# A change to a kernel

A Trainium2 kernel in raw Bass. Each change is traced through the code before it is run; then its result is given, and at the end why.

## The inputs

The reference program's inputs, by name, type and shape:

~~~text
L0_attn_x: float32 [8, 512, 128]
L0_attn_Wq: float32 [128, 128]
L0_attn_bq: float32 [128]
L0_attn_Wdown: float32 [128, 32]
L0_attn_bdown: float32 [32]
L0_attn_Wup: float32 [32, 256]
L0_attn_bup: float32 [256]
L0_attn_Wout: float32 [128, 128]
L0_attn_bout: float32 [128]
L0_ffn_ln1_weight: float32 [128]
L0_ffn_ln1_bias: float32 [128]
L0_ffn_ln2_weight: float32 [128]
L0_ffn_ln2_bias: float32 [128]
L0_ffn_qkv_weight: float32 [192, 128]
L0_ffn_proj_weight: float32 [128, 128]
L0_ffn_router_weight: float32 [128, 8]
L0_ffn_moe_w1: float32 [8, 128, 256]
L0_ffn_moe_w2: float32 [8, 256, 128]
~~~

## The kernel

This version passes the check below. Parts that the changes do not touch are left out, as marked.

~~~python
from contextlib import ExitStack
import numpy as np
import concourse.bass as bass
from concourse import mybir
F32 = mybir.dt.float32
BF16 = mybir.dt.bfloat16
U32 = mybir.dt.uint32
ALU = mybir.AluOpType
ACT = mybir.ActivationFunctionType
AX_X = mybir.AxisListType.X
P = 128
S, T, D = 8, 512, 128
TT = T // P
NT = S * TT
H, HD = 16, 8
LAT = 32
G, QH = 4, 4
GW = (QH + 2) * HD
QKV = G * GW
E, FF, TOPK = 8, 256, 2
FH = FF // P
CAP = int(np.ceil(S * T * TOPK / E * 1.25))
CT = CAP // P
SLOTS = E * CAP
HALVES = NT * E // P
EPS = 1e-5
SCALE = float(1.0 / np.sqrt(np.float32(HD)))
NEG = -3.0e38
TURNS = [(kind, int(h), g) for kind, h in ("z0", "z1", "z2", "x0", "z3", "b0", "x1", "b1", "x2", "x3", "b2", "b3") for g in range(2)]
PIECES = [("qkv", h, j) for h in range(TT) for j in reversed(range(S // 2))]
PIECE_BANK, VALUE_BANK, SUM_BANK = 2, 3, 4
# ... lines 32 to 53 stand in the diff
def build(nc, x, wq, bq, wdown, bdown, wupk, wupv, wout, bout, ln1w, ln1b, ln2w, ln2b,
          wqkv, wproj, wrouter, w1, w2, cos, sin, identf, ones1, tri, allones, rev8, ebase, dump, earlier, out):
    slots_d = nc.dram_tensor("slot_rows", (SLOTS + S * T * TOPK, ROW), F32, kind="Internal").ap()
    expert_d = nc.dram_tensor("expert_rows", (SLOTS + TOPK * CAP + FIRST_EMPTY, D), F32, kind="Internal").ap()
    with ExitStack() as ctx:
        def sb(name, shape, dt=F32):
            return ctx.enter_context(nc.sbuf_tensor(name, shape, dt))
        def ps(name, shape, dt=F32):
            return ctx.enter_context(nc.psum_tensor(name, shape, dt))
        def sem(name):
            return ctx.enter_context(nc.semaphore(name))
        def room(of, at, *shape):
            n = int(np.prod(shape))
            names = [f"a{k}" for k in range(len(shape))]
            return of[:, at:at + n].rearrange(f"p ({' '.join(names)}) -> p {' '.join(names)}", **dict(zip(names, shape)))
        first = dict(identf=identf, ln1w=ln1w, wqkv=wqkv, ln1b=ln1b, wrouter=wrouter, ln2w=ln2w)
        later = dict(wdown=wdown, bdown=bdown, wq=wq, bq=bq, wupk=wupk, wupv=wupv, wproj=wproj, ln2b=ln2b,
                     wout=wout, bout=bout.rearrange("(o d) -> o d", o=1), ones1=ones1, rev8=rev8, ebase=ebase, dump=dump, tri=tri, allones=allones, earlier=earlier)
        sizes = dict(identf=[P, P], ln1w=[P, 1], ln1b=[P, 1], wqkv=[P, QKV], wdown=[P, LAT], bdown=[LAT, 1], wq=[P, D], bq=[1, D],
                     wupk=[LAT + 1, D], wupv=[LAT + 1, D], wproj=[P, D],
                     ln2w=[P, 1], ln2b=[P, 1], wrouter=[P, E], wout=[P, D], bout=[1, D], ones1=[1, P], rev8=[P, E], ebase=[P, E],
                     dump=[P, TOPK * NT], tri=[P, P], allones=[P, P], earlier=[P, HALVES * NT * E])
        wx = sb("wx", [P, 4, D])
        parts = dict(wq=wx[:, 0, :], wupk=wx[0:LAT + 1, 1, :], wupv=wx[0:LAT + 1, 2, :], bq=wx[0:1, 3, :])
        C = {n: parts[n] if n in parts else sb("c_" + n, sizes[n], BF16 if n in ("tri", "allones", "earlier") else F32) for n in [*first, *later]}
# ... lines 79 to 85 left out
        block_q = room(rows_all, 0, TT, G, S, QH * HD)
        block_kv = sb("block_kv", [P, TT, S, ZQ - D])
        q_copy = room(block_kv[:].rearrange("p a s c -> p (a s c)"), 0, S, 2 * D)
        z2x = room(rows_all, 0, TT, S, ROW)
        xr = room(rows_all, 0, S, TT, D)
        qkv_h = sb("qkv_h", [P, 3, S, TT * D])
        k_all, v_all = qkv_h[:, 1], qkv_h[:, 2]
        pool_prod = room(qkv_h[:, 0].rearrange("p s c -> p (s c)"), 0, 2, H * H * HD)
        prod = sb("prod", [P, 6 * H * H * HD])
        prodA, prodB, prodC = (room(prod, i * 2 * H * H * HD, 2, H * H * HD) for i in range(3))
        empty = room(prod, 12288 - 2 * CT * ROW, 2, CT, ROW)
        score = sb("score", [P, 2, TT * H * H])
        hmax = sb("hmax", [P, 2, TT * H])
        hsum = sb("hsum", [P, 2, TT * H])
        stat = sb("stat", [P, NT, 6])
        rows_of = "mean spread dev dev_z inv inv_z off off_z dif sq ratio mean2 dev2 inv2 off2".split()
        mom = sb("mom", [P, len(rows_of), NT])
        flat = sb("flat", [P, 8 * CAP])
        zb = room(flat, 0, 2, S, D)
        wpx = room(flat, 10064, PQ)
        zT = room(flat, 2048, 2, S * P)
        bT = room(flat, 4096, S * P)
        block_out = room(flat, 5120, 2, S, D)
        less0, only0 = room(flat, 7168, P), room(flat, 7296, P)
        wqkv_s, router_s = room(flat, 7424, QKV), room(flat, 7616, E)
        spread2, spread2b, wprojT = room(flat, 7680, P), room(flat, 7808, P), room(flat, 7936, P)
        rlog = room(flat, 8064, NT, E)
        rtmp = room(flat, 8320, NT, E)
        xe = room(flat, 0, 2, CT, ROW)
        xeT = room(flat, 2 * CT * ROW, CAP)
        hT = room(flat, 2 * CT * ROW + CAP, FH, CAP)
        ye = room(flat, 2 * CT * ROW + 3 * CAP, 2, CT, D)
        w1_sb = room(flat, 2 * CT * ROW + 5 * CAP, 2, FF)
        w2_sb = room(flat, 2 * CT * ROW + 5 * CAP + 2 * FF, 2, FH, D)
# ... lines 120 to 130 stand in the diff
            return room(prod, (2 * kind + par) * 2 * UNIT, 2, UNIT)[:, :, at:at + (S - t) * QH * HD]
        grid = 2 * S * S * QH
        sc = score[:].rearrange("p l m -> p (l m)")[:, 0:grid].rearrange("p (l m t) -> p l m t", l=2, t=S)
        sc2 = [score[:].rearrange("p l m -> p (l m)")[:, (1 + i) * grid:(2 + i) * grid].rearrange("p (l m t) -> p l m t", l=2, t=S) for i in range(2)]
        ssum = [hsum[:, i, :].rearrange("p (l m) -> p l m", l=2) for i in range(2)]
        logit = sb("logit", [P, NT, E])
        best = sb("best", [P, TOPK, NT])
        onehot = room(flat, 2048, TOPK, NT, E)
        place = room(flat, 2560, NT, E)
        kept = room(flat, 2816, NT, E)
        placed = room(flat, 3072, TOPK, NT, E)
        tmp1 = sb("tmp1", [P, NT])
        slot = sb("slot", [P, TOPK, NT])
        other = sb("other", [P, TOPK, NT])
        gate = sb("gate", [P, TOPK, NT])
        ebase1 = sb("ebase1", [P, E])
        gate_e, to_e, to_at = sb("gate_e", [P, 3, CT]), sb("to_e", [P, 3, CT]), sb("to_at", [P, 3, CT], U32)
# ... lines 148 to 150 left out
        banks = ps("banks", [P, 8 * T])
        bank = [banks[:, i * T:(i + 1) * T] for i in range(8)]
        smax = bank[VALUE_BANK][:, S * G * HD:S * G * HD + 2 * S * QH].rearrange("p (l m) -> p l m", l=2)
        names = """first_in consts_in filled folds_made scaled_made wz_ready wz_kept lat_ready lat_kept wx_ready wx_kept
# ... lines 155 to 159 left out
            q_ready q_read k_ready k_kept v_ready v_read q_copied pool_made pool_read qk_summed own row_diff row_exp pv_made pv_summed ao_done ao_ready aoT_done attn_ready attn_done
            part_ready part_kept told gate_known to_known
            tail_in tail_sum row_sum silu_done gate_done res_done pool_gate pool_res""".split()
        W = {n: sem(n) for n in names}
# ... lines 164 to 168 left out
        def wait_past(eng, name, count):
            if count > 0:
                eng.wait_ge(W[name] if isinstance(name, str) else name, count)
# ... lines 172 to 175 left out
        def mrow(name, h, end=None):
            return mom[:, rows_of.index(name), h * S:(end or h + 1) * S]
        def turn_of(kind, h, g):
            k = TURNS.index((kind, h, g))
            return k + 1, bank[k % 2]
        def piece_of(kind, i, j):
            k = PIECES.index((kind, i, j))
# ... lines 183 to 185 left out
        def bank_free(k):
            return max([i + 1 for i in range(k) if piece_bank(i) == piece_bank(k)], default=0)
# ... lines 188 to 191 left out
        def head_outside(s):
            return s in PE_PV
        def qk_product(eng, dst, s, a, q=None):
            at = slice(a * D, (a + 1) * D)
            if s == PE_SCORES and a < 2:
                return eng.tensor_tensor(dst.rearrange("p (d h g) -> p d h g", h=H, g=H),
                                         bank[Q_BANK[s]][:, at].rearrange("p (h d) -> p d h", d=HD).unsqueeze(3).broadcast_to([P, HD, H, H]),
                                         k_all[:, s, at].rearrange("p (d g) -> p d g", d=HD).unsqueeze(2).broadcast_to([P, HD, H, H]), ALU.mult)
            return eng.tensor_tensor(dst.rearrange("p (h g d) -> p h g d", h=H, g=H),
                                     (bank[Q_BANK[s]][:, at] if q is None else q).rearrange("p (h d) -> p h d", d=HD).unsqueeze(2).broadcast_to([P, H, H, HD]),
                                     k_all[:, s, at].rearrange("p (g d) -> p g d", d=HD).unsqueeze(1).broadcast_to([P, H, H, HD]), ALU.mult)
        def pv_product(eng, s, a):
            p = score[:, s % 2, a * H * H:(a + 1) * H * H].rearrange("p (h g) -> p h g", g=H)
            v = bank[V_BANK[s]][:, a * D:(a + 1) * D]
            if head_outside(s):
                return eng.tensor_tensor(value_pair(s, a // 2)[:, a % 2, :].rearrange("p (h g d) -> p h g d", g=H, h=H),
                                         p.unsqueeze(3).broadcast_to([P, H, H, HD]),
                                         v.rearrange("p (g d) -> p g d", g=H).unsqueeze(1).broadcast_to([P, H, H, HD]), ALU.mult)
            return eng.tensor_tensor(value_pair(s, a // 2)[:, a % 2, :].rearrange("p (h d g) -> p h d g", g=H, h=H),
                                     p.unsqueeze(2).broadcast_to([P, H, HD, H]),
                                     v.rearrange("p (d g) -> p d g", g=H).unsqueeze(1).broadcast_to([P, H, HD, H]), ALU.mult)
        @block.sync
        def _(sp):
# ... lines 215 to 217 left out
            for n, src in first.items():
                sp.dma_start(C[n][:], src).then_inc(W["first_in"], 16)
            for h in range(1, TT):
                load_x(h)
            for n, src in later.items():
                sp.dma_start(C[n][:], src).then_inc(W["consts_in"], 16)
# ... lines 224 to 234 left out
            def load_rows(e):
                for q, (at, n) in enumerate(chunks):
# ... lines 237 to 265 left out
        def _(dve):
# ... lines 267 to 275 left out
            count = {"moments": 0, "route": 0, "own": 0, "q_read": 0, "v_read": 0, "pool_read": 0}
            def link(name, ins):
                ins.then_inc(W[name], 1)
                count[name] += 1
                dve.wait_ge(W[name], count[name])
            def rows_seen(h):
# ... lines 282 to 284 left out
                count["moments"] += 1
            def spreads(h, end, mean, dev, done):
                J = slice(h * S, end * S)
                dve.wait_ge(W["moments"], count["moments"])
# ... lines 289 to 295 left out
            def scales(h, end, nth):
                dve.wait_ge(W["dev_done"], nth)
                at = rows_of.index("inv")
# ... lines 299 to 315 left out
            def fold():
                dve.wait_ge(W["first_in"], n_first)
                V.tensor_scalar(keep[:], C["identf"][:, 0:1], -1.0, 1.0, ALU.mult, ALU.add)
                V.tensor_copy(only0[:, 0:1], C["ln1b"][:])
                V.tensor_scalar(less0, C["identf"][:], C["identf"][:, 0:1], None, ALU.subtract).then_inc(W["folds_made"], 1)
# ... lines 321 to 378 left out
            def residual(h):
# ... lines 380 to 382 left out
                for j, (b, lo, hi) in enumerate(PROJ_GROUPS):
# ... lines 384 to 464 left out
            flat_ne = lambda v: v.rearrange("p k n e -> p k (n e)")
            step(V.tensor_tensor(place, pos, each(ebase1[:], NT), ALU.add))
            step(V.scalar_tensor_tensor(kept, pos, float(CAP), place, ALU.is_lt, ALU.mult))
            step(V.tensor_tensor(flat_ne(placed), flat_ne(onehot), kept.rearrange("p n e -> p (n e)").unsqueeze(1).broadcast_to([P, TOPK, NT * E]), ALU.mult))
            step(V.tensor_reduce(slot[:], placed, AX_X, ALU.add))
            V.scalar_tensor_tensor(told[1], token_row(slot[:, 1], 0, TT), -2.0, less, ALU.mult, ALU.subtract)
            step(V.tensor_scalar(other[:], slot[:], 0.0, None, ALU.is_equal))
            step(V.scalar_tensor_tensor(placed[:, 0, 0:TOPK * NT // E].rearrange("p n e -> p (n e)").rearrange("p (k n) -> p k n", k=TOPK), dump, 1.0, other[:], ALU.add, ALU.mult))
            behind = placed[:, 0, 0:TOPK * NT // E].rearrange("p n e -> p (n e)").rearrange("p (k n) -> p k n", k=TOPK)
            V.scalar_tensor_tensor(scatter_at[:], slot[:], -1.0, behind, ALU.add, ALU.add).then_inc(W["index_done"], 1)
            def own(ins):
                link("own", ins)
            def pairs(s, p):
                dve.wait_ge(W["q_ready"], s + 1)
                dve.wait_ge(W["k_kept"], s + 1)
                if s in POOL_SCORES and p == 1:
                    n = list(POOL_SCORES).index(s)
                    dve.wait_ge(W["pool_made"], n + 1)
                    link("pool_read", V.tensor_reduce(score[:, s % 2, 2 * p * H * H:], pool_prod.rearrange("p l (m d) -> p (l m) d", d=HD), AX_X, ALU.add))
                    return
                wait_past(dve, "own", count["own"])
                for i in range(2):
                    m = qk_product(V, score_pair(s, p)[:, i, :], s, 2 * p + i)
                if (s, p) == (PE_SCORES, 0):
                    m.then_inc(W["q_read"], 1)
                    count["q_read"] += 1
                    return
                link("q_read", m)
                own(V.tensor_reduce(score[:, s % 2, 2 * p * H * H:2 * (p + 1) * H * H], score_pair(s, p).rearrange("p l (m d) -> p (l m) d", d=HD), AX_X, ALU.add))
            rows = lambda v: v.rearrange("p (m g) -> p m g", g=H)
            def differences(s):
                if s == PE_SCORES:
                    half = TT * H // 2
                    parts = [(rows(bank[SCORE_BANK]), slice(0, half)), (rows(score[:, s % 2, half * H:]), slice(half, 2 * half))]
                    dve.wait_ge(W["qk_summed"], 1)
                    for src, at in parts:
                        i = V.tensor_reduce(hmax[:, s % 2, at], src, AX_X, ALU.max)
                    own(i)
                    for src, at in parts:
                        i = V.tensor_tensor(rows(score[:, s % 2, at.start * H:at.stop * H]), src, hmax[:, s % 2, at].unsqueeze(2).broadcast_to([P, half, H]), ALU.subtract)
                    i.then_inc(W["row_diff"], 1)
                    return
                src = rows(score[:, s % 2])
                own(V.tensor_reduce(hmax[:, s % 2], src, AX_X, ALU.max))
                V.tensor_tensor(src, src, hmax[:, s % 2].unsqueeze(2).broadcast_to([P, TT * H, H]), ALU.subtract).then_inc(W["row_diff"], 1)
            def totals(s):
                dve.wait_ge(W["row_exp"], s + 1)
                own(V.tensor_reduce(hsum[:, s % 2], rows(score[:, s % 2]), AX_X, ALU.add))
                own(V.reciprocal(hsum[:, s % 2], hsum[:, s % 2]))
            def values(s, p):
# ... lines 515 to 524 stand in the diff
                    m.then_inc(W["pv_made"], 1)
                    return
                link("v_read", m)
                own(V.tensor_reduce(k_all[:, s, 2 * p * D:2 * (p + 1) * D], value_pair(s, p).rearrange("p l (m g) -> p (l m) g", g=H), AX_X, ALU.add))
            def normalize_last(p):
                at = slice(2 * p * D, 2 * (p + 1) * D)
                V.tensor_tensor(k_all[:, S - 1, at].rearrange("p (m d) -> p m d", d=HD), k_all[:, S - 1, at].rearrange("p (m d) -> p m d", d=HD),
# ... lines 532 to 539 stand in the diff
                                hsum[:, s % 2].unsqueeze(2).broadcast_to([P, TT * H, HD]), ALU.mult).then_inc(W["ao_done"], 1)
            def row_sum(s):
                dve.wait_ge(moe_in[s], 16)
                n = 2 * (s - PE_ROWS)
                V.tensor_tensor(yg[:, s, :, 0, :], yg[:, s, :, 0, :], yg[:, s, :, 1, :], ALU.add).then_inc(W["row_sum"], 1)
                dve.wait_ge(W["row_sum"], n + 1)
                V.tensor_tensor(yg[:, s, :, 0, :], yg[:, s, :, 0, :], xn_all[:, :, s, :], ALU.add).then_inc(W["row_sum"], 1)
            def gated_last(p):
                at = slice(2 * p * D, 2 * (p + 1) * D)
                dve.wait_ge(W["silu_done"], S)
                dve.wait_ge(W["attn_ready"], S + p)
                V.tensor_tensor(v_all[:, S - 1, at], v_all[:, S - 1, at], bank[LAST_OUT[p]][:, 0:2 * D], ALU.mult).then_inc(W["gate_done"], 1)
                dve.wait_ge(W["gate_done"], p + 1)
                dve.wait_ge(W["tail_in"], 16)
                V.tensor_tensor(xr[:, S - 1, 2 * p:2 * p + 2], xr[:, S - 1, 2 * p:2 * p + 2], v_all[:, S - 1, at].rearrange("p (a d) -> p a d", a=2), ALU.add).then_inc(W["res_done"], 1)
            dve.wait_ge(W["zero_out"], 16 * 2 * CT)
            dve.wait_ge(W["zero_rows"], 16 * S)
            pairs(0, 0)
            pairs(0, 1)
            for s in range(S):
                if s < S - 1:
                    differences(s)
# ... lines 562 to 568 stand in the diff
                totals(s)
                values(s, 0)
# ... lines 571 to 576 stand in the diff
                    normalize_last(1)
                    row_sum(s)
                elif s not in PE_PV:
                    normalize(s)
            for p in range(2):
                gated_last(p)
        @block.tensor
        def _(pe):
            M = nc.tensor
            def turn(kind, h, g, src):
                k, dst = turn_of(kind, h, g)
                wait_past(pe, "turn_kept", k - 2)
                for a in range(TT):
                    i = M.transpose(dst[:, a * P:(a + 1) * P], src[:, g * TT + a, :], C["identf"][:])
                i.then_inc(W["turned"], 1)
            pe.wait_ge(W["first_in"], n_first)
            pe.wait_ge(W["filled"], 2)
            pe.wait_ge(W["folds_made"], 1)
            pe.wait_ge(W["scaled_made"], 1)
            M.matmul(bank[5][:, 0:QKV], less0, wqkv_s, start=True, stop=False)
            M.matmul(bank[5][:, 0:QKV], only0, C["wqkv"][:], start=False, stop=True)
            M.matmul(bank[5][:, QKV:ZQ], less0, router_s, start=True, stop=True).then_inc(W["wz_ready"], 1)
# ... lines 599 to 603 left out
            def project_rows(h, pieces):
                for j in pieces:
# ... lines 606 to 608 left out
                    for i in range(2):
                        m = M.matmul(dst[:, i * ZQ:(i + 1) * ZQ], zT[:, h % 2, (2 * j + i) * P:(2 * j + i + 1) * P], wz[:], start=True, stop=True)
# ... lines 611 to 619 left out
            M.matmul(bank[5][0:LAT, 0:D], C["wdown"][:], less0, start=True, stop=True)
            M.transpose(bank[5][:, D:2 * D], C["wproj"][:], C["identf"][:]).then_inc(W["lat_ready"], 1)
            M.matmul(bank[6][:, 0:D], less0, C["wq"][:], start=True, stop=False)
            M.matmul(bank[6][:, 0:D], C["identf"][0:1, :], C["bq"][:], start=False, stop=True)
            pe.wait_ge(W["lat_kept"], 1)
            M.matmul(bank[6][:, D:2 * D], m33[:], C["wupk"][:], start=True, stop=True)
            M.matmul(bank[6][:, 2 * D:3 * D], m33[:], C["wupv"][:], start=True, stop=True).then_inc(W["wx_ready"], 1)
            pe.wait_ge(W["router_made"], 1)
            M.matmul(bank[7][:, 0:E], spread2, C["wrouter"][:], start=True, stop=True)
            M.matmul(bank[7][:, E:2 * E], spread2b, C["wrouter"][:], start=True, stop=True)
            pe.wait_ge(W["turned_w_kept"], 1)
            M.matmul(bank[7][:, 2 * E:3 * E], wprojT, router_s, start=True, stop=True).then_inc(W["router_ready"], 1)
# ... lines 632 to 635 left out
            def value_sums(u):
# ... lines 637 to 641 left out
                for t in range(S):
                    i = M.matmul(total[:, :, t * QH:, :], C["identf"][:], from_key(1, par, t).rearrange("p l (m d) -> p l m d", d=HD),
# ... lines 644 to 649 left out
            def project_block(h):
# ... lines 651 to 655 left out
                for b, lo, hi in PROJ_GROUPS:
                    pe.wait_ge(W["turn_kept"], turn_of("b", h, 0 if hi <= TT else 1)[0])
                    for s in range(lo, hi):
                        i = M.matmul(bank[b][:, (s - lo) * PQ:(s - lo + 1) * PQ], bT[:, s * P:(s + 1) * P], wpx, start=True, stop=True)
                    i.then_inc(W["proj_ready"], 1)
            def project_heads(s, dst, block):
                pe.wait_ge(W["wx_kept"], 1)
                pe.wait_ge(W["turn_kept"], turn_of("x", TT - 1, s // TT)[0])
                for a in range(TT):
                    i = M.matmul(dst[:, a * D:(a + 1) * D], v_all[:, s, a * D:(a + 1) * D], wx[:, block, :], start=True, stop=True)
                return i
            def q_read(s):
                pe.wait_ge(W["q_read"], sum(1 if i in POOL_SCORES else 2 for i in range(s + 1)))
                wait_past(pe, "q_copied", sum(i in POOL_SCORES for i in range(s + 1)))
            def project_q(s):
                earlier = [i for i in range(s) if Q_BANK[i] == Q_BANK[s]]
                if earlier:
                    q_read(earlier[-1])
                elif Q_BANK[s] == PIECE_BANK:
                    pe.wait_ge(W["piece_kept"], len(PIECES))
                elif Q_BANK[s] == VALUE_BANK:
                    pe.wait_ge(W["s_diff"], 2 * TT)
                    pe.wait_ge(W["pv_prod"], 2 * TT)
                else:
                    pe.wait_ge(W["h1_done"], TT)
                    pe.wait_ge(W["proj_read"], TT)
                project_heads(s, bank[Q_BANK[s]], 0).then_inc(W["q_ready"], 1)
            def project_k(s):
                if s == 0:
                    pe.wait_ge(W["h1_done"], TT)
                    pe.wait_ge(W["proj_read"], TT)
                wait_past(pe, "k_kept", s)
                project_heads(s, bank[OUT_BANK], 1).then_inc(W["k_ready"], 1)
            def v_read(s):
                if s in PE_PV:
                    pe.wait_ge(W["pv_made"], 2 * PE_PV.index(s) + 2)
                else:
# ... lines 693 to 705 stand in the diff
            value_sums(0)
            project_rows(2, (1, 0))
            value_sums(1)
            turn_normed(0)
            turn_twice_normed(3)
            turn_block(0)
            value_sums(2)
            project_block(0)
            project_rows(3, (3, 2))
            value_sums(3)
            project_rows(3, (1, 0))
            turn_normed(1)
            turn_block(1)
            value_sums(4)
            project_block(1)
            turn_normed(2)
            value_sums(5)
# ... lines 723 to 736 left out
            for h in range(HALVES):
                i = M.matmul(bank[1][:, h * P:(h + 1) * P], mask[:, h * P:(h + 1) * P], C["allones"][:], start=True, stop=True)
            i.then_inc(W["tot_ready"], 1)
            M.matmul(bank[0][:, 0:NT * E], C["tri"][:], mask, start=True, stop=False)
            pe.wait_ge(W["tot_kept"], 1)
            for h in range(HALVES):
                i = M.matmul(bank[0][:, 0:NT * E], tot16[:, h * P:(h + 1) * P], C["earlier"][:, h * NT * E:(h + 1) * NT * E],
                             start=False, stop=(h == HALVES - 1))
            i.then_inc(W["pos_ready"], 1)
            def expert(e):
                par = e % 2
                def free(k):
                    if PARTS * e + k >= BANKS:
                        pe.wait_ge(W["part_kept"], PARTS * e + k - BANKS + 1)
                    return bank[k % BANKS]
                for q in range(3):
                    dst = free(q)
                    pe.wait_ge(xe_in[3 * par + q], 16 * (e // 2 + 1))
                    for a in range(4 * q, min(4 * q + 4, CT)):
                        i = M.transpose(dst[:, (a % 4) * P:(a % 4 + 1) * P], xe[:, par, a, 2:2 + D], C["identf"][:])
                    i.then_inc(W["part_ready"], 1)
                pe.wait_ge(w_in[par], 32 * (e // 2 + 1))
                for f in range(FH):
                    for m, (at, n) in enumerate(chunks):
                        dst = free(3 + 3 * f + m)
# ... lines 762 to 767 stand in the diff
                    for a in range(4 * q, min(4 * q + 4, CT)):
                        for f in range(FH):
                            i = M.matmul(dst[:, (a % 4) * P:(a % 4 + 1) * P], hT[:, f, a * P:(a + 1) * P],
                                         w2_sb[:, par, f, :], start=(f == 0), stop=(f == FH - 1))
                    i.then_inc(W["part_ready"], 1)
            def sum_scores():
                pe.wait_ge(W["q_read"], 2 * PE_SCORES + 1)
                for d in range(HD):
# ... lines 776 to 798 stand in the diff
                    i = M.matmul(bank[OUT_BANK][:, a * D:(a + 1) * D], aoT[:, a * P:(a + 1) * P], C["wout"][:], start=False, stop=(a == TT - 1))
                i.then_inc(W["attn_ready"], 1)
            def tail_start(s):
                wait_past(pe, "silu_done", s - TAIL_BANKS + 1)
                M.matmul(bank[s % TAIL_BANKS].rearrange("p (a d) -> p a d", a=TT), C["identf"][:], xn_all[:, :, s, :], start=True, stop=False)
            def tail_sum(s):
                pe.wait_ge(moe_in[s], 16)
                for k in range(TOPK):
                    i = M.matmul(bank[s % TAIL_BANKS].rearrange("p (a d) -> p a d", a=TT), C["identf"][:], yg[:, s, :, k, :], start=False, stop=(k == TOPK - 1))
                i.then_inc(W["tail_sum"], 1)
            def last_bias(p):
                M.matmul(bank[LAST_OUT[p]][:, 0:2 * D].rearrange("p (a d) -> p a d", a=2), C["ones1"][:], C["bout"][:].unsqueeze(1).broadcast_to([1, 2, D]), start=True, stop=False)
            def attention_out_last(p):
                pe.wait_ge(W["ao_done"], S + p)
                for a in range(2):
                    i = M.transpose(bank[LAST_TURNED[p]][:, a * P:(a + 1) * P], k_all[:, S - 1, (2 * p + a) * D:(2 * p + a + 1) * D], C["identf"][:])
                i.then_inc(W["ao_ready"], 1)
                pe.wait_ge(W["aoT_done"], S + p)
                for a in range(2):
                    i = M.matmul(bank[LAST_OUT[p]][:, a * D:(a + 1) * D], aoT[:, (2 * p + a) * P:(2 * p + a + 1) * P], C["wout"][:], start=False, stop=(a == 1))
                i.then_inc(W["attn_ready"], 1)
            project_v(1)
            for s in range(1, S):
                project_k(s)
            project_q(2)
            project_q(3)
# ... lines 825 to 849 stand in the diff
                if e == 2:
# ... lines 851 to 875 stand in the diff
        @block.scalar
        def _(act):
            A = nc.scalar
            def twice_normed(h):
                act.wait_ge(W["off_done"], min(h, 1) + 1)
                if h >= 2:
                    act.wait_ge(W["turned"], turn_of("z", h - 2, 1)[0])
                for s in range(S // 2 if h < 2 else S):
                    i = A.activation(zb[:, h % 2, s, 1:], xn_all[:, h, s, 1:], ACT.Identity, bias=mrow("off_z", h)[:, s:s + 1], scale=mrow("inv_z", h)[:, s:s + 1])
                i.then_inc(W["zb_part"], 1)
            def normed(h):
                act.wait_ge(W["zb_part"], h + 1)
                wait_past(act, "zb_done", min(h + 1, 2))
                for s in range(S):
                    i = A.activation(xn_all[:, h, s, :], xn_all[:, h, s, :], ACT.Identity, bias=mrow("off", h)[:, s:s + 1], scale=mrow("inv", h)[:, s:s + 1])
                i.then_inc(W["xn_done"], 1)
            def keep_turned(kind, h, g, dst):
                k, src = turn_of(kind, h, g)
                act.wait_ge(W["turned"], k)
                A.copy(dst[:, g * T:(g + 1) * T], src[:]).then_inc(W["turn_kept"], 1)
# ... lines 896 to 900 left out
            def keep_qkv(h, pieces):
                for j in pieces:
                    k, src = piece_of("qkv", h, j)
                    act.wait_ge(W["piece_ready"], k)
                    two = src[:, 0:2 * ZQ].rearrange("p (a c) -> p a c", a=2)
                    A.copy(block_q[:, h, :, 2 * j:2 * j + 2, :].rearrange("p g a c -> p a g c"), two[:, :, 0:D].rearrange("p a (g c) -> p a g c", g=G))
                    A.copy(block_kv[:, h, 2 * j:2 * j + 2, :], two[:, :, D:]).then_inc(W["piece_kept"], 1)
            def keep_normed(h):
                for g in range(2):
                    k, src = turn_of("x", h, g)
                    act.wait_ge(W["turned"], k)
                    A.activation(v_all[:, g * TT:(g + 1) * TT, h * D:(h + 1) * D], src[:].rearrange("p (s d) -> p s d", s=TT), ACT.Identity,
                                 bias=C["identf"][:, 0:1], scale=keep[:]).then_inc(W["turn_kept"], 1)
# ... lines 914 to 917 left out
            def keep_k(s):
                act.wait_ge(W["k_ready"], s + 1)
                own = 2 if s == PE_SCORES else 0
                if own:
                    A.copy(k_all[:, s, 0:own * D].rearrange("p (a d g) -> p a g d", a=own, d=HD), bank[OUT_BANK][:, 0:own * D].rearrange("p (a g d) -> p a g d", a=own, d=HD))
                A.copy(k_all[:, s, own * D:], bank[OUT_BANK][:, own * D:]).then_inc(W["k_kept"], 1)
            def copy_q(s):
                act.wait_ge(W["q_ready"], s + 1)
                A.copy(q_copy[:, s], bank[Q_BANK[s]][:, 2 * D:]).then_inc(W["q_copied"], 1)
# ... lines 927 to 975 left out
            A.activation(spread2, C["identf"][:], ACT.Identity, bias=C["ln2w"][:], scale=0.0)
            A.activation(spread2b, C["identf"][:], ACT.Identity, bias=C["ln2b"][:], scale=0.0).then_inc(W["router_made"], 1)
# ... lines 978 to 1013 left out
            rows_of_slots(1)
            second_roots(TT - 1, TT, 2)
            keep_k(0)
            act.wait_ge(W["tot_ready"], 1)
            A.copy(tot16[:], bank[1][:, 0:NT * E]).then_inc(W["tot_kept"], 1)
            act.wait_ge(W["diff_done"], 1)
            A.activation(gate[:, 1, :], tmp1[:], ACT.Exp).then_inc(W["route_exp"], 1)
            def exponentials(s):
                act.wait_ge(W["row_diff"], s + 1)
                A.activation(score[:, s % 2, :], score[:, s % 2, :], ACT.Exp, scale=SCALE).then_inc(W["row_exp"], 1)
            def expert(e):
                par = e % 2
                wait_past(act, "part_ready", PARTS * e)
                for m, (at, n) in enumerate(chunks):
                    act.wait_ge(W["part_ready"], PARTS * e + m + 1)
                    A.activation(xeT[:, at:at + n], bank[m % BANKS][:, 0:n], ACT.Identity, bias=C["ln2b"][:], scale=C["ln2w"][:]).then_inc(W["part_kept"], 1)
                for f in range(FH):
                    for m, (at, n) in enumerate(chunks):
# ... lines 1032 to 1039 stand in the diff
                    k = 3 + 3 * FH + q
                    act.wait_ge(W["part_ready"], PARTS * e + k + 1)
# ... lines 1042 to 1051 stand in the diff
                act.wait_ge(W["ao_ready"], S + p)
                act.wait_ge(W["attn_ready"], S - 1)
                A.copy(aoT[:, 2 * p * P:2 * (p + 1) * P], bank[LAST_TURNED[p]][:, 0:2 * P]).then_inc(W["aoT_done"], 1)
            def gates(s):
                act.wait_ge(W["v_ready"], s + 1)
                if s < PE_ROWS:
                    act.wait_ge(W["tail_sum"], s + 1)
                    A.activation(v_all[:, s, :], bank[s % TAIL_BANKS], ACT.Silu).then_inc(W["silu_done"], 1)
                else:
                    act.wait_ge(W["row_sum"], 2 * (s - PE_ROWS) + 2)
                    A.activation(v_all[:, s, :].rearrange("p (a d) -> p a d", a=TT), yg[:, s, :, 0, :], ACT.Silu).then_inc(W["silu_done"], 1)
            keep_k(1)
            rows_of_slots(2)
            keep_k(2)
            rows_of_slots(3)
            for s in range(3, S):
                keep_k(s)
            exponentials(0)
# ... lines 1070 to 1090 stand in the diff
            keep_attention_last(1)
        @block.gpsimd
        def _(pool):
            Q = nc.gpsimd
            Q.memset(empty, 0.0).then_inc(W["empty_clear"], 1)
            pool.wait_ge(W["consts_in"], n_consts)
            pool.wait_ge(W["empty_clear"], 1)
            Q.tensor_scalar(empty[:, :, :, 1], C["dump"][:].rearrange("p (k n) -> p k n", k=TOPK)[:, :, 0:CT], float(FIRST_EMPTY), None, ALU.add).then_inc(W["empty_made"], 1)
            def key_products(u):
                h, par = u // 2, u % 2
                wait_past(pool, "qk_score", u - 1)
                q = block_q[:, h, 2 * par:2 * par + 2].rearrange("p l s (q d) -> p l (s q) d", d=HD)
                for t in reversed(range(S)):
                    pool.wait_ge(W["piece_kept"], piece_of("qkv", h, t // 2)[0])
                    Q.tensor_tensor(from_key(0, par, t).rearrange("p l (m d) -> p l m d", d=HD), q[:, :, t * QH:],
                                    block_key(h, par, t).unsqueeze(2).broadcast_to([P, 2, (S - t) * QH, HD]), ALU.mult).then_inc(W["qk_prod"], 1)
            for u in range(2 * TT):
                key_products(u)
            def score_products(s, tiles=(0, 1)):
                n = list(POOL_SCORES).index(s)
                pool.wait_ge(W["k_kept"], s + 1)
                pool.wait_ge(W["q_copied"], n + 1)
# ... lines 1113 to 1119 left out
            for h in range(TT):
                pool.wait_ge(W["z2_done"], h + 1)
                for s in range(S):
                    if h * S + s in AMID_SLOTS:
                        score_products(min(POOL_SCORES), (AMID_SLOTS[h * S + s],))
                    n = s * TT + h
                    for k, part in enumerate((FIRST, SECOND)):
# ... lines 1127 to 1141 left out
            for e in range(E):
                if e + 1 < E:
                    read_slots(e + 1)
                for s in [i for i, after in POOL_SCORES.items() if after == e]:
# ... lines 1146 to 1160 left out
def kernel(L0_attn_x, L0_attn_Wq, L0_attn_bq, L0_attn_Wdown, L0_attn_bdown, L0_attn_Wup, L0_attn_bup, L0_attn_Wout,
# ... lines 1162 to 1166 left out
    wup = np.concatenate([np.asarray(L0_attn_Wup), np.asarray(L0_attn_bup)[None]]).reshape(LAT + 1, H, 2, HD)
    col = lambda v: np.asarray(v).reshape(-1, 1)
    own = np.ascontiguousarray
    freq = (1.0 / 10000.0 ** (np.arange(0, HD, 2, dtype=np.float32) / np.float32(HD))).astype(np.float32)
    angle = (np.arange(T, dtype=np.float32)[:, None] * freq).reshape(TT, P, 1, 1, HD // 2).transpose(1, 0, 2, 3, 4)
    table = lambda first, second: own(np.broadcast_to(np.concatenate([first, second], 3), (P, TT, H, 2, HD // 2)), np.float32).reshape(P, TT * D)
    bf16 = ml_dtypes.bfloat16
    token = np.arange(NT)[None, None, :] * P + np.arange(P)[:, None, None]
    arrays = dict(
        x=np.asarray(L0_attn_x), wq=np.asarray(L0_attn_Wq), bq=np.asarray(L0_attn_bq)[None], wdown=np.asarray(L0_attn_Wdown),
        bdown=col(L0_attn_bdown), wupk=own(wup[:, :, 0].reshape(LAT + 1, D)), wupv=own(wup[:, :, 1].transpose(0, 2, 1)).reshape(LAT + 1, D),
        wout=np.asarray(L0_attn_Wout), bout=np.asarray(L0_attn_bout),
        ln1w=col(L0_ffn_ln1_weight), ln1b=col(L0_ffn_ln1_bias), ln2w=col(L0_ffn_ln2_weight), ln2b=col(L0_ffn_ln2_bias),
        wqkv=own(np.asarray(L0_ffn_qkv_weight).T), wproj=own(np.asarray(L0_ffn_proj_weight).T),
        wrouter=np.asarray(L0_ffn_router_weight), w1=np.asarray(L0_ffn_moe_w1), w2=np.asarray(L0_ffn_moe_w2),
        cos=table(np.cos(angle), np.cos(angle)), sin=table(-np.sin(angle), np.sin(angle)),
        identf=np.eye(P, dtype=np.float32), ones1=np.ones((1, P), np.float32),
        earlier=own(np.kron(np.triu(np.ones((NT, NT), np.float32), 1), np.eye(E, dtype=np.float32))
# ... lines 1185 to 1196 left out
~~~

## The check

Each version is built for the chip and then run in the instruction-level simulator with its race detector on. The run must end, and the outputs must be finite and agree with the reference within bounds. A version can fail by a data race, a semaphore race, a deadlock, NaN or inf, wrong values, a read of memory that it has not written, or a refusal by the build. The simulator fills memory that was never written with NaN and refuses most reads of bytes that still belong to an earlier tile.

## Change 1, to the kernel above

~~~diff
--- before.py
+++ after.py
@@ -32,22 +32,21 @@
 PROJ_GROUPS = [(5, 0, 3), (6, 3, 6), (7, 6, 8)]
 PQ = D + E
 ZQ = QKV + E
-PE_PV = [0, 1, 2, 6]
+PE_PV = [0, 1, 2, 4, 6]
 Q_BANK = (2, 3, 2, 5, 3, 5, 3, 5)
 V_BANK = (4, 1, 4, 4, 6, 4, 6, 4)
 PE_SCORES, SCORE_BANK = 1, 0
 AMID_SLOTS = {11: 0, 22: 1}
 POOL_SCORES = {3: -1, 4: 0, 5: 1, 6: 3}
 BANKS = 3
-HEAD_BANK, LATE_HEAD_BANK, OUT_BANK = 6, 5, 7
+HEAD_BANK, OUT_BANK = 6, 7
 ORDER = [i // 2 + i % 2 * (E // 2) for i in range(E)]
 ROW = D + 4
 FIRST, SECOND = slice(0, D + 2), slice(2, ROW)
 FIRST_EMPTY = 3
-EXPONENTIAL_AFTER = {0: 3, 2: 4}
-EXPONENTIAL_WITHIN = {5: 5}
+EXPONENTIAL_AFTER = {0: 3, 2: 4, 4: 5, 6: 6}
 COPY_AFTER = {0: 5, 2: 6}
-OUT_AFTER = {0: 1, 2: 2, 3: 3, 6: 4}
+OUT_AT = {0: 1, 2: 2, 3: 3, 6: 4, 7: 5}
 POOL_GATES = S - 1
 TAIL_BANKS, PE_ROWS = 4, 6
 LAST_TURNED, LAST_OUT = (6, 0), (2, 3)
@@ -120,11 +119,10 @@
         yg = room(flat, 0, S, TT, TOPK, D)
         aoT = sb("aoT", [P, T])
         def score_pair(s, p):
-            return prodA if (s, p) <= (PE_SCORES, 0) else prodC
+            return prodB if (s, p) <= (PE_SCORES, 0) else prodC
         def value_pair(s, p):
-            return (prodB, prodA)[p] if s < S - 1 else (prodC, prodB)[p]
-        def head_bank(s):
-            return bank[HEAD_BANK if s < S // 2 else LATE_HEAD_BANK]
+            return (prodA, prodB)[p] if s in PE_PV else prodC
+        value_four = room(prod, 0, TT, H * H * HD)
         UNIT = S * (S + 1) // 2 * QH * HD
         def from_key(kind, par, t):
             at = (t * S - t * (t - 1) // 2) * QH * HD
@@ -515,10 +513,10 @@
                 dve.wait_ge(W["v_ready"], s + 1)
                 if (s, p) == (0, 1):
                     dve.wait_ge(W["qk_summed"], 1)
-                if s < S - 1:
-                    wait_past(dve, "pv_summed", max([2 * n + p + 1 for n, i in enumerate(PE_PV) if i < s], default=0))
-                elif p == 1:
-                    dve.wait_ge(W["pv_summed"], 2 * PE_PV.index(S - 2) + 1)
+                if s in PE_PV:
+                    wait_past(dve, "pv_summed", PE_PV.index(s))
+                else:
+                    wait_past(dve, "own", count["own"])
                 for a in (2 * p, 2 * p + 1):
                     m = pv_product(V, s, a)
                 if s in PE_PV:
@@ -532,8 +530,8 @@
                                 hsum[:, (S - 1) % 2, 2 * p * H:2 * (p + 1) * H].unsqueeze(2).broadcast_to([P, 2 * H, HD]), ALU.mult).then_inc(W["ao_done"], 1)
             def normalize(s):
                 if s in PE_PV:
-                    dve.wait_ge(W["pv_summed"], 2 * PE_PV.index(s) + 2)
-                    src = head_bank(s)
+                    dve.wait_ge(W["pv_summed"], PE_PV.index(s) + 1)
+                    src = bank[HEAD_BANK]
                 else:
                     src = k_all[:, s]
                 V.tensor_tensor(k_all[:, s].rearrange("p (m d) -> p m d", d=HD), src.rearrange("p (m d) -> p m d", d=HD),
@@ -562,7 +560,7 @@
                 if s + 1 < S:
                     pairs(s + 1, 0)
                     pairs(s + 1, 1)
-                if s - 1 in PE_PV and s < S - 1:
+                if s - 1 in PE_PV and s < S // 2:
                     normalize(s - 1)
                 if s == S - 2:
                     differences(s + 1)
@@ -571,6 +569,8 @@
                 if s == S - 1:
                     normalize_last(0)
                     row_sum(s - 1)
+                elif s > S // 2 and s - 1 in PE_PV:
+                    normalize(s - 1)
                 values(s, 1)
                 if s == S - 1:
                     normalize(s - 1)
@@ -693,13 +693,13 @@
                     pe.wait_ge(W["v_read"], 2 * [i for i in range(S) if i not in PE_PV].index(s) + 2)
             def project_v(s):
                 earlier = [i for i in range(s) if V_BANK[i] == V_BANK[s]]
-                if earlier:
+                if V_BANK[s] == HEAD_BANK:
+                    pe.wait_ge(W["ao_done"], max(i for i in PE_PV if i < s) + 1)
+                elif earlier:
                     v_read(earlier[-1])
                 elif V_BANK[s] == SUM_BANK:
                     pe.wait_ge(W["unit_kept"], 2 * TT)
                     pe.wait_ge(W["piece_kept"], len(PIECES))
-                elif V_BANK[s] == HEAD_BANK:
-                    pe.wait_ge(W["ao_done"], PE_PV[2] + 1)
                 else:
                     pe.wait_ge(W["tot_kept"], 1)
                 project_heads(s, bank[V_BANK[s]], 3 if head_outside(s) else 2).then_inc(W["v_ready"], 1)
@@ -762,6 +762,8 @@
                         pe.wait_ge(W["part_kept"], PARTS * e + m + 1)
                         M.matmul(dst[:, 0:n], w1_sb[:, par, f * P:(f + 1) * P], xeT[:, at:at + n],
                                  start=True, stop=True).then_inc(W["part_ready"], 1)
+                if e in OUT_AT:
+                    turn_heads(OUT_AT[e])
                 for q in range(3):
                     dst = free(3 + 3 * FH + q)
                     pe.wait_ge(W["part_kept"], PARTS * e + 3 + 3 * (FH - 1) + q + 1)
@@ -776,23 +778,22 @@
                     i = M.matmul(bank[SCORE_BANK].rearrange("p (a m) -> p a m", a=2), C["identf"][:],
                                  score_pair(PE_SCORES, 0).rearrange("p a (d m) -> p d a m", d=HD)[:, d], start=(d == 0), stop=(d == HD - 1))
                 i.then_inc(W["qk_summed"], 1)
-            def sum_values(s, p):
+            def sum_values(s):
                 n = PE_PV.index(s)
-                pe.wait_ge(W["pv_made"], 2 * n + p + 1)
-                if s < S // 2:
+                pe.wait_ge(W["pv_made"], 2 * n + 2)
+                if V_BANK[s] != HEAD_BANK:
                     wait_past(pe, "ao_done", PE_PV[n - 1] + 1 if n else 0)
-                else:
-                    q_read(S - 1)
                 for g in range(H):
-                    i = M.matmul(head_bank(s)[:, 2 * p * D:2 * (p + 1) * D].rearrange("p (a h d) -> p a h d", a=2, h=H), C["identf"][:],
-                                 value_pair(s, p).rearrange("p a (h g d) -> p g a h d", g=H, h=H)[:, g], start=(g == 0), stop=(g == H - 1))
+                    i = M.matmul(bank[HEAD_BANK].rearrange("p (a h d) -> p a h d", a=TT, h=H), C["identf"][:],
+                                 value_four.rearrange("p a (h g d) -> p g a h d", g=H, h=H)[:, g], start=(g == 0), stop=(g == H - 1))
                 i.then_inc(W["pv_summed"], 1)
-            def attention_out(s):
+            def turn_heads(s):
                 pe.wait_ge(W["ao_done"], s + 1 if s < S - 2 else S)
                 wait_past(pe, "attn_done", s)
                 for a in range(TT):
                     i = M.transpose(bank[OUT_BANK][:, a * P:(a + 1) * P], k_all[:, s, a * D:(a + 1) * D], C["identf"][:])
                 i.then_inc(W["ao_ready"], 1)
+            def attention_out(s):
                 pe.wait_ge(W["aoT_done"], s + 1)
                 M.matmul(bank[OUT_BANK].rearrange("p (a d) -> p a d", a=TT), C["ones1"][:], C["bout"][:].unsqueeze(1).broadcast_to([1, TT, D]), start=True, stop=False)
                 for a in range(TT):
@@ -825,25 +826,22 @@
             pe.wait_ge(W["index_done"], 1)
             pe.wait_ge(W["k_kept"], S)
             sum_scores()
-            sum_values(0, 0)
-            sum_values(0, 1)
+            sum_values(0)
             project_v(2)
             project_q(4)
             pe.wait_ge(W["row_diff"], PE_SCORES + 1)
+            turn_heads(0)
             attention_out(0)
-            sum_values(1, 0)
-            sum_values(1, 1)
+            sum_values(1)
             pe.wait_ge(W["index_done"], 1)
             q_read(2)
             for e in range(E):
                 expert(e)
+                if e in OUT_AT:
+                    attention_out(OUT_AT[e])
                 if e == 0:
-                    sum_values(2, 0)
+                    sum_values(2)
                     project_v(3)
-                    sum_values(2, 1)
-                if e in OUT_AFTER:
-                    attention_out(OUT_AFTER[e])
-                if e == 0:
                     project_q(5)
                 if e == 1:
                     project_v(4)
@@ -851,25 +849,26 @@
                     project_q(6)
                     project_v(5)
                 if e == 4:
+                    sum_values(4)
                     project_q(7)
+                if e == 6:
                     project_v(6)
             pe.wait_ge(W["part_kept"], PARTS * E)
             project_v(7)
-            attention_out(5)
             q_bank = TAIL_BANKS - 1
             q_read(max(i for i in range(S) if Q_BANK[i] == q_bank))
             for s in range(TAIL_BANKS):
                 tail_start(s)
-            sum_values(6, 0)
+            sum_values(6)
             for s in range(TAIL_BANKS):
                 tail_sum(s)
-            sum_values(6, 1)
             for s in range(TAIL_BANKS, PE_ROWS):
                 tail_start(s)
                 tail_sum(s)
             pe.wait_ge(W["silu_done"], 5)
             for p in range(2):
                 last_bias(p)
+            turn_heads(6)
             attention_out(6)
             for p in range(2):
                 attention_out_last(p)
@@ -1032,8 +1031,8 @@
                         k = 3 + 3 * f + m
                         act.wait_ge(W["part_ready"], PARTS * e + k + 1)
                         A.activation(hT[:, f, at:at + n], bank[k % BANKS][:, 0:n], ACT.Gelu_apprx_tanh).then_inc(W["part_kept"], 1)
-                if e in EXPONENTIAL_WITHIN:
-                    exponentials(EXPONENTIAL_WITHIN[e])
+                if e in OUT_AT:
+                    keep_heads(OUT_AT[e])
                 act.wait_ge(W["gate_known"], e + 1)
                 wait_past(act, ye_out[par], 16 * CT * (e // 2))
                 for q in range(3):
@@ -1042,10 +1041,11 @@
                     for a in range(4 * q, min(4 * q + 4, CT)):
                         i = A.activation(ye[:, par, a, :], bank[k % BANKS][:, (a % 4) * D:(a % 4 + 1) * D], ACT.Copy, scale=gate_e[:, e % 3, a:a + 1])
                     i.then_inc(W["part_kept"], 1)
-            def keep_attention(s):
+            def keep_heads(s):
                 act.wait_ge(W["ao_ready"], s + 1)
                 wait_past(act, "attn_ready", s)
                 A.copy(aoT[:], bank[OUT_BANK]).then_inc(W["aoT_done"], 1)
+            def keep_attention(s):
                 act.wait_ge(W["attn_ready"], s + 1)
                 A.copy(k_all[:, s, :], bank[OUT_BANK]).then_inc(W["attn_done"], 1)
             def keep_attention_last(p):
@@ -1070,21 +1070,21 @@
             copy_q(3)
             exponentials(1)
             copy_q(4)
+            keep_heads(0)
             keep_attention(0)
             exponentials(2)
             for e in range(E):
                 expert(e)
-                if e in OUT_AFTER:
-                    keep_attention(OUT_AFTER[e])
+                if e in EXPONENTIAL_AFTER:
+                    exponentials(EXPONENTIAL_AFTER[e])
+                if e in OUT_AT:
+                    keep_attention(OUT_AT[e])
                 if e in COPY_AFTER:
                     copy_q(COPY_AFTER[e])
-                if e in EXPONENTIAL_AFTER:
-                    exponentials(EXPONENTIAL_AFTER[e])
-            exponentials(6)
             exponentials(7)
-            keep_attention(5)
             for s in range(S - 1):
                 gates(s)
+            keep_heads(6)
             keep_attention(6)
             keep_attention_last(0)
             gates(S - 1)
~~~

### Trace

1. Hunks in order.
 - Constants: `PE_PV` gains 4. `LATE_HEAD_BANK` goes, and `EXPONENTIAL_AFTER` and `OUT_AT` are rescheduled.
 - Buffers: `score_pair` uses prodB for (0,0), (0,1), (1,0), else prodC. `value_pair` uses prodA/prodB for `PE_PV`, else prodC. `value_four` covers prod 0:8192.
 - Vector `values`, `normalize` and loop: `pv_summed` counts once per s, and `normalize(4)` moves inside s=5.
 - Tensor: `project_v` waits, `turn_heads` split from `attention_out`, `sum_values(s)` over all four tiles in bank 6, new loop order.
 - Scalar: `keep_heads` split off and called inside `expert`, exponentials moved.

2. Shapes. H*H*HD = 2048, so prodA = 0:4096, prodB = 4096:8192, prodC = 8192:12288. `pv_product` writes `value_pair(s, a // 2)[:, a % 2, :]`, so tile a sits at a*2048, which is exactly `value_four[:, a]`. The moving operand is 4*16*8 = 512 columns and the output is one full 2 KiB bank, the Trainium skill's PSUM limit for one matmul. Legal.

3. Does every s still get one `normalize`? The early place (`s < S // 2`) serves 0, 1, 2 at s=1, 2, 3. The `elif s > S // 2` place serves 4 at s=5. s=3 and 5 serve themselves, and 6 goes at s=7. `ao_done` reads 1, 2, 3, 4, then 5 (s=4), 6 (s=5), 7 (`normalize_last(0)`), 8 (s=6), 9. `turn_heads` waits s+1, and 8 for s=6, which agrees.

4. prodB early. `pairs(0,0)`, `pairs(0,1)` and `pairs(1,0)` each begin with `wait_past(dve, "own", ...)`, so each write follows the previous reduce. The tensor engine reads prodB in `sum_scores`. Can `values(0,1)` overwrite it? `dve.wait_ge(W["qk_summed"], 1)` precedes that write. `values(0,0)` takes prodA, which no score uses now. The earlier `from_key` products there (0:9216) feed work ahead of `project_q(0)` on the in-order tensor queue and ahead on the vector side.

5. prodA/prodB later. `values(1)` waits pv_summed>=1, `values(2)` 2, `values(4)` 3, `values(6)` 4. Each `sum_values` adds one, in the order 0, 1, 2, 4, 6, so each wait names the sum that last read the buffer. `pv_made` gains two per s, and `2 * n + 2` gives 2, 4, 6, 8, 10. Ordered both ways.

6. prodC. `values(3,0)`, shared with `pairs(4,0)`, waits `own` at its full count, and `own` links every reduce of prodC. `values(3,1)`, `pairs(5,0)`, `values(5,*)`, `pairs(6,0)`, `pairs(7,*)` and `values(7,*)` take the same wait. `empty` overlaps prodC, but `zero_out` and `zero_rows` are awaited before the first pair.

7. Bank 6 now holds V(4), V(6) and all head sums. The skill says concurrent accesses to one bank × quadrant collide.
 - `sum_values(1)` waits ao_done>=1 and `sum_values(2)` waits >=2.
 - `project_v(4)` waits `max(i for i in PE_PV if i < 4) + 1` = 3, so `normalize(2)` has read.
 - `sum_values(4)` skips the `ao_done` wait, but pv_made>=8 means the vector engine finished reading V(4).
 - `project_v(6)` waits ao_done>=5, which is `normalize(4)`. `sum_values(6)` waits pv_made>=10.
 - `attention_out_last(0)` transposes into bank 6 after ao_done>=8, which is `normalize(6)`.
 Bank 5 no longer carries heads, so dropping `q_read(S - 1)` loses nothing.

8. Bank 7 and `aoT`. `turn_heads(s)` waits attn_done>=s, and `keep_heads(s)` waits ao_ready>=s+1 and attn_ready>=s. `attention_out(s)` waits aoT_done>=s+1 before writing bank 7 again, and `keep_attention` waits attn_ready>=s+1. The chain closes for s=0..6.

9. Deadlock, first trips. The tensor engine stops in `sum_values(0)` for pv_made 2. The vector engine needs q_ready 2, row_exp 1 and qk_summed 1, all issued earlier. Next, row_diff>=2 comes from `differences(1)`, and `turn_heads(0)` needs `normalize(0)`, pv_summed 1. The scalar engine has `copy_q(4)` (q_ready 5, already projected), then `keep_heads(0)`. `sum_values(1)` needs pv_made 4, from row_exp 2. No cycle.

10. Expert 0. `turn_heads(1)` sits after the hidden matmuls, and the scalar engine drains all of hT before `keep_heads(1)`, so both reach the same place. ao_done 2 needs pool_made 1 (from the slot loop) and pv_summed 2. `exponentials(3)` then needs row_diff 4, which needs `values(2,1)`: v_ready 3, pv_summed 2 and row_exp 3 exist. The tensor engine meanwhile does `sum_values(2)` on pv_made 6, `project_v(3)`, and `project_q(5)` on q_read 7.

11. Middle trips.
 - e=1: `project_v(4)` needs ao_done 3, hence pool_made 2, made in pool's e=0 with q_copied 2 already given.
 - e=2: `turn_heads(2)` needs attn_done 2, given after e=0. `exponentials(4)` needs `differences(4)`, after `values(3)` (v_ready 4, row_exp 4). `project_v(5)` needs v_read 2 from the same values.
 - e=4: `sum_values(4)` needs pv_made 8: row_exp 5 (after e=2), v_ready 5 (after e=1), pool_made 3 (pool e=1, q_copied 3 after e=0).

12. Could `normalize(4)` hang `turn_heads(4)` in e=6? It needs pv_summed 4 (e=4), `values(5,0)` with row_exp 6 (scalar, after e=4) and v_ready 6 (e=2), and pool_made 4 (pool e=3, `copy_q(6)` after e=2). All are earlier. `exponentials(6)` after e=6 needs `differences(6)`, reachable after `normalize(5)`. `turn_heads(5)` in e=7 needs ao_done 6 and attn_done 5. Both arrive.

13. Tail. `sum_values(6)` needs row_exp 7 and v_ready 7 (e=6). At s=7 the vector engine needs row_exp 8 (`exponentials(7)`, before the gates) and v_ready 8 (`project_v(7)`, v_read 4). `gates(6)` needs `row_sum(6)`, issued before `normalize(6)`. `turn_heads(6)` needs ao_done 8 and attn_done 6. `keep_heads(6)` follows the gates, whose `tail_sum` increments come earlier on the tensor queue.

14. Reused small buffers. `normalize(4)` reads hsum[0] at s=5, and `totals(6)` rewrites it only at s=6. Values for s=4 use wx block 3 through `head_outside`, the layout the head-outside product expects. k_all[4] was fully consumed by `pairs(4,0)` and pool's `score_products(4)` before being overwritten.

15. Weighing. Hidden lines could still use a removed name, but the printed lines show none. The riskiest new access is `sum_values(4)` overwriting V(4) in bank 6 without an `ao_done` wait; `pe.wait_ge(W["pv_made"], 2 * n + 2)` closes it. Forecast: passes.

Verdict before the run: it passes the check (chance of passing: 83 in 100).

### Result

The version failed with a data race.

~~~text
PsumBankConflict: PSUM bank conflict (core 0): DVE READ(banks) and the earlier Activation READ(banks) both use PSUM bank 5, partitions 0-31, and nothing orders them: the earlier instruction is Activation instruction #210 and engine DVE is only synchronized with Activation instructions through #208.
Prior Instruction I-2727 : ACT TensorCopy wait:S[q_ready]>=6 out=[dt.float32@block_kv_set+1280:[[2304, 128], [1, 256]]] in=[dt.float32@banks_set+2816:[[4096, 128], [1, 256]]]  update:S[q_copied]++1
Current Instruction I-997 : DVE TensorTensor wait:S[own]>=22 out=[dt.float32@prod_set+8192:[[12288, 128], [1, 2048]]] in=[dt.float32@banks_set+2560:[[4096, 128], [8, 16], [0, 16], [1, 8]], dt.float32@qkv_h_set+6656:[[12288, 128], [0, 16], [1, 128]]] op=AluOpType.mult 
~~~

## Trying a fix

The current line is `pairs(5, 0)`: it reads bank 5 (2560) with `k_all[5]` (6656). The prior one is `copy_q(5)`, reading that bank from 2816, `q_ready` 6. Two readers on different engines collide too. `pairs(5, 0)` runs after `totals(3)`, so it knows the scalar engine through `exponentials(3)`, which fits #208; `keep_attention(1)` and `copy_q(5)` fit #209 and #210. The change set this off by moving `exponentials(EXPONENTIAL_AFTER[e])` ahead of `copy_q(COPY_AFTER[e])`; before, `row_exp` 4 covered the copy. After expert 2, `exponentials(4)` likewise precedes `copy_q(6)`, exposing `pairs(6, 0)` in bank 3. The vector engine needs the copy finished before it reads Q. Reordering the scalar calls would also do; a `q_copied` wait in `pairs` keeps the new schedule and covers every slot of `POOL_SCORES`.

~~~diff
--- before.py
+++ after.py
@@ -476,4 +476,6 @@
                 dve.wait_ge(W["q_ready"], s + 1)
                 dve.wait_ge(W["k_kept"], s + 1)
+                if s in POOL_SCORES:
+                    dve.wait_ge(W["q_copied"], list(POOL_SCORES).index(s) + 1)
                 if s in POOL_SCORES and p == 1:
                     n = list(POOL_SCORES).index(s)
~~~

Slots 3 to 6 wait for `q_copied` 1 to 4, which one in-order engine raises, so both bank reads are ordered. The risk is a cycle. `copy_q(5)` needs `project_q(5)`, reachable with `pv_made` 6 and `q_read` 7; `copy_q(6)` needs `project_q(6)`, reachable with `q_read` 8. Neither needs the pair that now waits, nor do `keep_attention(1)` and `keep_attention(2)` ahead of them. Another conflict hidden by the first remains the larger doubt. Chance of passing: 86 in 100.

The patched version passed the check.

The pass confirms that ordering each VectorE Q read after its `copy_q` ends the report; the patched version was not run on a chip. The new wait cures bank 5 and, by the code, bank 3, though no run reported bank 3. For slots 3 and 4 it adds nothing, since `row_exp` 2 and 3 already imply their copies. It gives up the overlap of `copy_q(5)` with `pairs(5, 0)`, which is the overlap that the collision rule forbids.

## Why change 1 failed

The deciding rule comes from the Trainium skill's PSUM page and the message: two engines may not access one bank × quadrant together, even for reads of disjoint columns. Before the change only the scalar queue's order protected these reads, through a semaphore meant for the exponentials. That page measured ScalarE-read with VectorE-read raising the error and returning mostly wrong data, so an overlap on a chip could give wrong scores.

The trace in hindsight. Step 7 quoted the collision rule but listed only bank 6 and closed bank 5 with "dropping `q_read(S - 1)` loses nothing". That considered head sums in bank 5, not the Q values that `Q_BANK` puts there for s = 3, 5 and 7.

Step 6 reached the failing instruction, `pairs(5,0)`, but tested its prodC output and not its bank 5 input. Steps 10 to 12 used `copy_q` and `exponentials` only as deadlock counts. They took an arrival "after e=0" or "after e=2" as enough, although the diff reverses the order inside that slot.

Step 7's sentence is true of the dropped `q_read(S - 1)`, but it does not close bank 5. In step 11, q_copied 3 after e=0 is true for Pool but says nothing about VectorE's first pair. Step 15 called `sum_values(4)` the riskiest new access, but that access is ordered, and its forecast of a pass was wrong. The change's last hunk, set beside `copy_q`, `Q_BANK` and the waits of `pairs` and `totals`, was enough to find the fault.

To carry over. When a change reorders instructions on one engine, list which later instruction's semaphore count had implied each moved one. Then recheck every other engine's access to the same PSUM bank and quadrant, reads against reads and disjoint columns included, and to the same SBUF bytes where either side writes.
